# A change to a kernel

A Trainium2 kernel in raw Bass for eight cores. Each change is traced through the code before it is run; then its result is given, and at the end why.

## The inputs

From the reference program:

~~~python
kernel_name = 'mk_seq_postln_d1_jaxref_1024_7b060e'
def setup_inputs(seed: int = 0):
    np.random.seed(seed)
    _w = jnp.asarray
    def _L0_attn_setup():
        import jax, jax.numpy as jnp
        import numpy as np
        import math
        B, S, E, H = (2, 2048, 1024, 16)
        D = E // H
        WINDOW = 512
        EPS = 1e-05
        def _layernorm(x, gamma, beta):
            mu = jnp.mean(x, axis=-1, keepdims=True)
            var = jnp.var(x, axis=-1, keepdims=True)
            return (x - mu) * jax.lax.rsqrt(var + EPS) * gamma + beta
        key = jax.random.key(seed)
        ks = jax.random.split(key, 5)
        return {'x': jax.random.normal(ks[0], (B, S, E), jnp.float32), 'W_qkv': jax.random.normal(ks[1], (E, 3 * E), jnp.float32) * E ** (-0.5), 'b_qkv': jax.random.normal(ks[2], (3 * E,), jnp.float32) * 0.02, 'q_gamma': jnp.ones((D,), jnp.float32), 'q_beta': jnp.zeros((D,), jnp.float32), 'k_gamma': jnp.ones((D,), jnp.float32), 'k_beta': jnp.zeros((D,), jnp.float32), 'W_out': jax.random.normal(ks[3], (E, E), jnp.float32) * E ** (-0.5), 'b_out': jax.random.normal(ks[4], (E,), jnp.float32) * 0.02}
    _L0_attn_in = _L0_attn_setup()
    def _L0_ffn_setup():
        import jax, jax.numpy as jnp
        import numpy as np
        EPS_RMS = 1e-06
        EPS_ACT = 1e-05
        def simple_rms_norm(x):
            ms = jnp.mean(jnp.square(x), axis=-1, keepdims=True)
            return x * jax.lax.rsqrt(ms + EPS_RMS)
        def activation_quant(x):
            absmax = jnp.max(jnp.abs(jax.lax.stop_gradient(x)), axis=-1, keepdims=True)
            scale = 127.0 / jnp.clip(absmax, EPS_ACT, None)
            q = jnp.clip(jnp.round(x * scale), -128.0, 127.0) / scale
            return x + jax.lax.stop_gradient(q - x)
        key = jax.random.key(seed)
        k1, k2, k3 = jax.random.split(key, 3)
        B, S, D_IN, D_OUT = (8, 8192, 1024, 1024)
        x = jax.random.normal(k1, (B, S, D_IN), dtype=jnp.float32)
        w_int8 = jax.random.randint(k2, (D_OUT, D_IN), -128, 128, dtype=jnp.int32)
        weight_scale = jnp.float32(127.0 / 0.06)
        bias = jax.random.normal(k3, (D_OUT,), dtype=jnp.float32) * 0.01
        return {'x': x, 'w_int8': w_int8, 'weight_scale': weight_scale, 'bias': bias}
    _L0_ffn_in = _L0_ffn_setup()
    _d = {
        "L0_attn_x": _L0_attn_in["x"],
        "L0_attn_W_qkv": _L0_attn_in["W_qkv"],
        "L0_attn_b_qkv": _L0_attn_in["b_qkv"],
        "L0_attn_q_gamma": _L0_attn_in["q_gamma"],
        "L0_attn_q_beta": _L0_attn_in["q_beta"],
        "L0_attn_k_gamma": _L0_attn_in["k_gamma"],
        "L0_attn_k_beta": _L0_attn_in["k_beta"],
        "L0_attn_W_out": _L0_attn_in["W_out"],
        "L0_attn_b_out": _L0_attn_in["b_out"],
        "L0_ffn_w_int8": _L0_ffn_in["w_int8"],
        "L0_ffn_weight_scale": _L0_ffn_in["weight_scale"],
        "L0_ffn_bias": _L0_ffn_in["bias"],
    }
    _x0 = _d["L0_attn_x"]
    _d["L0_attn_x"] = jax.random.normal(jax.random.fold_in(jax.random.key(seed), 1), (8, 2048, 1024), dtype=_x0.dtype)
    del _x0
    return _d
~~~

## The kernel

This version passes the check below. Parts that the changes do not touch are left out, as marked.

~~~python
import numpy as np
import ml_dtypes
import contextlib
import math
import concourse.bass as bass
import concourse.mybir as mybir
from concourse.bass_utils import run_bass_kernel_spmd
F32 = mybir.dt.float32
BF16 = mybir.dt.bfloat16
I32 = mybir.dt.int32
AF = mybir.ActivationFunctionType
ALU = mybir.AluOpType
AX = mybir.AxisListType
BF16NP = ml_dtypes.bfloat16
S = 2048
E = 1024
H = 16
D = 64
NT = S // 128
NG = NT // 4
NP = NG * 8
ALPHA = 0.5
MAGIC = 12582912.0
DEN = 2.0 ** -60
NKEY = 63
FIRST = -3
FOLD = 6
TAIL = NT - 4
U_R4 = ([(4, 0, 0, 4)], "diag0")
U_R3 = ([(3, 0, 0, 4)], "far3")
U_R20 = ([(2, 0, 0, 3), (0, 384, 0, 1)], "far23")
U_R57 = ([(5, 0, 1, 3), (7, 384, 3, 1)], "diag03")
U_R16 = ([(1, 0, 0, 2), (6, 256, 2, 2)], "far1diag2")
U_R6 = ([(6, 256, 2, 2)], "diag2")
def units(g):
    return [U_R4, U_R57, U_R6] if g == 0 else [U_R4, U_R3, U_R20, U_R57, U_R16]
def base(p):
    return 3 * p if p < 8 else 24 + 5 * (p - 8)
def pv_units(s, j):
    out = []
    if 0 <= s < NP:
        out += [(s, i) for i in {3: [0, 1], 4: [2]}.get(j, [])]
    if 8 <= s - 1 < NP:
        out += [(s - 1, i) for i in {0: [3], 1: [4]}.get(j, [])]
    return out
def proj_tile(s):
    g, c = s // 8 - 1, s % 8
    return 4 * g + c if c < 4 and 0 <= g < NG - 1 else None
def ffn_tile(s):
    t = proj_tile(s - 4)
    return t
def chunk(s):
    return s + 3 if 0 <= s + 3 < NP else None
def v_units(s):
    return [(v, v // 8, v % 4, v % 8 // 4)
            for v in {-3: [], -2: [0, 1], -1: [2, 3]}.get(s, [s + 4]) if v < NP]
def build_nc():
    nc = bass.Bass("TRN2", target_bir_lowering=False)
    def dram(n, shape, dt_=F32):
        return nc.dram_tensor(n, shape, dt_, kind="ExternalInput").ap()
    d_x = dram("x", [S, E])
    d_xT = dram("xT", [NG, 128, 8, 512])
    d_wqk = dram("wqk", [8, 128, 8, 256])
    d_wv = dram("wv", [128, 8, E])
    d_wo = dram("wo", [128, 8, E])
    d_w8 = dram("w8", [128, 8, E], I32)
    d_cv = dram("cv", [128, 32])
    d_bo = dram("bo", [128, E])
    d_fb = dram("fb", [128, E])
    d_cb = dram("cb", [128, 896], BF16)
    d_pc = dram("pc", [128, 128])
    d_out = nc.dram_tensor("out", [S, E], F32, kind="ExternalOutput").ap()
    st = contextlib.ExitStack()
    with st:
        def sb(n, s, dt_):
            return st.enter_context(nc.sbuf_tensor(n, s, dt_)).ap()
        def ps(n, s, dt_):
            return st.enter_context(nc.psum_tensor(n, s, dt_)).ap()
        def sem(n):
            return st.enter_context(nc.semaphore(n))
        wqk = sb("wqk_s", [128, 8 * 8 * 256], BF16).rearrange("p (c k n) -> p c k n", k=8, n=256)
        wv = sb("wv_s", [128, 8 * E], BF16).rearrange("p (k n) -> p k n", n=E)
        wo = sb("wo_s", [128, 8 * E], BF16).rearrange("p (k n) -> p k n", n=E)
        wf = sb("wf_s", [128, 8 * E], BF16).rearrange("p (k n) -> p k n", n=E)
        xT = [sb("xT%d" % i, [128, 8 * 512], BF16).rearrange("p (k n) -> p k n", n=512)
              for i in range(2)]
        kT = sb("kT", [128, 8 * 1024], BF16).rearrange("p (c n) -> p c n", n=1024)
        qa = [sb("qa%d" % i, [128, 8 * 512], BF16).rearrange("p (c n) -> p c n", n=512)
              for i in range(2)]
        vt = sb("vt", [128, 8 * 8 * 192], BF16).rearrange("p (t c n) -> p t c n", c=8, n=192)
        pT = [sb("pT%d" % i, [128, 1024], BF16) for i in range(4)]
        xh_all = sb("xh", [128, 4 * E], F32)
        xh = [xh_all[:, i * E:(i + 1) * E] for i in range(4)]
        wst = [xh_all[:, i * 2048:(i + 1) * 2048] for i in range(2)]
        q8 = [sb("q8_%d" % i, [128, E], BF16) for i in range(2)]
        q8T = [sb("q8T%d" % i, [128, E], BF16) for i in range(2)]
        zb = [sb("zb%s" % n, [128, 512], BF16) for n in "qk"]
        sq = [sb("sq%s" % n, [128, 512], BF16) for n in "qk"]
        lnv = sb("lnv", [128, 1024], F32)
        nrm = sb("nrm", [128, 512], BF16)
        q8s = sb("q8s", [128, 512], BF16)
        bd = sb("bd", [128, 512], BF16)
        crep = sb("crep", [128, 512], BF16)
# ... lines 104 to 184 left out
        def half(ap, h):
            return ap[:, h * 512:(h + 1) * 512]
        def both(ap, c0, c1):
            return ap.rearrange("p (h n) -> p h n", n=512)[:, :, c0:c1]
        def sync_program(e):
            e.dma_start(out=cv, in_=d_cv).then_inc(s_const, 16)
# ... lines 191 to 198 left out
            for t in range(NT):
                if t < 4:
                    e.wait_ge(s_cen, 8)
                    e.wait_ge(s_cen2, 8)
                else:
                    if t - 4 < TAIL - 1:
                        e.wait_ge(s_out, t - 3)
                    else:
                        e.wait_ge(s_out2, 1)
                    e.dma_start(out=d_out[(t - 4) * 128:(t - 3) * 128, :], in_=xh[t % 4]
# ... lines 209 to 212 left out
            for t in range(NT - 4, NT):
                if t < NT - 1:
                    e.wait_ge(s_out2, t - TAIL + 2)
                else:
                    e.wait_ge(s_out, TAIL)
                e.dma_start(out=d_out[t * 128:(t + 1) * 128, :], in_=xh[t % 4]
# ... lines 219 to 221 left out
        def tensor_program(e):
            free = {}
            def take(bank):
                if bank in free:
                    e.wait_ge(*free[bank])
# ... lines 227 to 239 left out
            def var(n, i):
                take("d1")
                e.wait_ge(s_sq, 2 * n + i + 1)
                e.matmul(d1, blk, sq[i], start=True, stop=True).then_inc(s_var, 1)
                free["d1"] = (s_lnv, 2 * n + i + 1)
            def guard(n):
                take("d1")
                e.wait_ge(s_q8s, n + 1)
                e.wait_ge(s_bd, n + 1)
                for i in range(4):
                    m = e.matmul(d1[:, i * 128:(i + 1) * 128], q8s[:, i * 128:(i + 1) * 128],
                                 bd[:, i * 128:(i + 1) * 128], start=True, stop=True)
                m.then_inc(s_gd, 1)
                free["d1"] = (s_cr, n + 1)
            def shift(n):
                take("d1")
                for i in range(4):
                    m = e.matmul(d1[:, i * 128:(i + 1) * 128], crep[:, i * 128:(i + 1) * 128],
                                 id32, start=True, stop=True)
                m.then_inc(s_C, 1)
                free["d1"] = (s_qp, n + 1)
            def v(u, g, i, hf):
                take("d0")
                if u % 8 == 0:
                    e.wait_ge(s_xT[g % 2], 16 * (g // 2 + 1))
                if u % 4 == 0 and g == 0:
                    e.wait_ge(s_wv[hf], 16)
                for k in range(8):
                    m = e.matmul(d0, xT[g % 2][:, k, i * 128:(i + 1) * 128], half(wv[:, k], hf),
                                 start=(k == 0), stop=(k == 7))
                m.then_inc(s_V, 1)
                free["d0"] = (s_vev, u + 1)
            def proj(t, hf):
                g, i = t // 4, t % 4
                take("d0")
                e.wait_ge(s_at, 8 * g + 8)
                for k in range(8):
                    m = e.matmul(d0, qa[g % 2][:, k, i * 128:(i + 1) * 128], half(wo[:, k], hf),
                                 start=(k == 0), stop=(k == 7))
                m.then_inc(s_proj, 1)
                free["d0"] = (s_h, 2 * t + hf + 1)
            def ffn(t, hf):
                take("d0")
                e.wait_ge(s_q8e, t + 1)
                if t == 0:
                    e.wait_ge(s_w8, 16)
                for k in range(8):
                    m = e.matmul(d0, q8T[t % 2][:, k * 128:(k + 1) * 128], half(wf[:, k], hf),
                                 start=(k == 0), stop=(k == 7))
                m.then_inc(s_ffn, 1)
                free["d0"] = (s_y, 2 * t + hf + 1)
            def q8_transposes(t):
                take("d1")
                e.wait_ge(s_q8, t + 1)
                for k in range(8):
                    m = e.transpose(d1b[:, k * 128:(k + 1) * 128],
                                    q8[t % 2][:, k * 128:(k + 1) * 128], ident)
                m.then_inc(s_q8T, 1)
                free["d1"] = (s_q8e, t + 1)
            def scores(p, u):
                g, c = p // 8, p % 8
                k = base(p) + u
                if u == 0:
                    e.wait_ge(s_qp, p + 1)
                if k >= 2:
                    e.wait_ge(s_exp, k - 1)
                for r, col, q0, nq in units(g)[u][0]:
                    slot = (4 * g - 4 + r) % 8
                    for h in range(2):
                        m = e.matmul(sc[k % 2][:, h * 512 + col:h * 512 + col + nq * 128],
                                     kT[64 * h:64 * h + 64, c, slot * 128:(slot + 1) * 128],
                                     qa[g % 2][64 * h:64 * h + 64, c, q0 * 128:(q0 + nq) * 128],
                                     start=True, stop=True)
                m.then_inc(s_S, 1)
            def pv(p, u):
                g, c = p // 8, p % 8
                k = base(p) + u
                if u == 0:
                    if p:
                        e.wait_ge(s_at, p)
                    e.wait_ge(s_vev, 8 * g + 4 * (c // 4) + 4)
                e.wait_ge(s_pm, k + 1)
                pieces = units(g)[u][0]
                last_u = len(units(g)) - 1
                for i, (r, col, q0, nq) in enumerate(pieces):
                    slot = (4 * g - 4 + r) % 8
                    for h in range(2):
                        m = e.matmul(ov[h][:, q0 * 128:(q0 + nq) * 128],
                                     vt[:, slot, c, 64 * h:64 * h + 128],
                                     pT[k % 4][:, h * 512 + col:h * 512 + col + nq * 128],
                                     start=(u == 0), stop=(u == last_u and i == len(pieces) - 1))
                m.then_inc(s_pv, 1)
            e.wait_ge(s_const, 48)
            e.matmul(d0[:, 0:16], pc, cv[:, 8:24], start=True, stop=True).then_inc(s_bmm, 1)
            free["d0"] = (s_pre, 2)
            for s in range(FIRST, NP):
                n = chunk(s)
                tp, tf = proj_tile(s), ffn_tile(s)
                tq = proj_tile(s - 3)
                for j in range(5):
                    if 0 <= s < NP and j < len(units(s // 8)):
                        scores(s, j)
                    if n is not None and j < 2:
                        z(n, j)
                    if j == 0 and FIRST + 2 <= s <= 8:
                        e.wait_ge(s_cr, s + 2)
                        shift(s + 1)
                    if j == 2:
                        for vu in v_units(s):
                            v(*vu)
                    if j >= 3 and tp is not None:
                        proj(tp, j - 3)
                    if j >= 3 and tf is not None:
                        ffn(tf, j - 3)
                    for p, u in pv_units(s, j):
                        pv(p, u)
                    if j == 0 and tq is not None:
                        q8_transposes(tq)
                    if n is not None and 1 <= j <= 2:
                        var(n, j - 1)
                    if j == 3 and chunk(s - 1) is not None:
                        guard(n - 1 if n is not None else NP - 1)
                    if j == 4 and s >= 8 and chunk(s - 1) is not None:
                        e.wait_ge(s_cr, chunk(s - 1) + 1)
                        shift(chunk(s - 1))
                    if s == FOLD and j >= 3:
                        take("d0")
                        e.wait_ge(s_wo, 16)
                        for k in range(8):
                            m = e.matmul(d0, bvr[:, k, :], half(wo[:, k], j - 3),
                                         start=(k == 0), stop=(k == 7))
                        m.then_inc(s_bmm, 1)
                        free["d0"] = (s_bo, j - 2)
            def proj_part(bank, t, hf, ks):
                for k in ks:
                    m = e.matmul(bank, qa[1][:, k, (t % 4) * 128:(t % 4 + 1) * 128],
                                 half(wo[:, k], hf), start=(k == 0), stop=(k == 7))
                if k == 7:
                    m.then_inc(s_proj, 1)
            def ffn_tail(t, bank):
                e.wait_ge(s_q8e2, t - TAIL + 1)
                for hf in range(2):
                    for k in range(8):
                        m = e.matmul(half(bank, hf), q8T[t % 2][:, k * 128:(k + 1) * 128],
                                     half(wf[:, k], hf), start=(k == 0), stop=(k == 7))
                    m.then_inc(s_ffn, 1)
            def transposes_tail(t, bank):
                e.wait_ge(s_q8, t + 1)
                for k in range(8):
                    m = e.transpose(bank.bitcast(BF16)[:, k * 128:(k + 1) * 128],
                                    q8[t % 2][:, k * 128:(k + 1) * 128], ident)
                m.then_inc(s_q8T, 1)
            take("d1")
            e.wait_ge(s_at, NP - 1)
            proj_part(d1, TAIL, 0, range(7))
            for p, u in pv_units(NP, 0) + pv_units(NP, 1):
                pv(p, u)
            take("d0")
            proj_part(d0, TAIL, 1, range(7))
            e.wait_ge(s_at, NP)
            proj_part(d1, TAIL, 0, [7])
            proj_part(d0, TAIL, 1, [7])
            e.wait_ge(s_exp, base(NP))
            for hf in range(2):
                proj_part(half(sc[0], hf), TAIL + 1, hf, range(8))
            for hf in range(2):
# ... lines 406 to 423 left out
        def vector_program(e):
            step = [0]
            def mark(i):
                step[0] += 1
                i.then_inc(s_dv, 1)
            def centre(c):
                w = wst[c % 2].rearrange("p (s u) -> p s u", u=64)
                wm = wmean[c % 2]
                e.wait_ge(s_wst[c % 2], 16 * (c // 2 + 1))
                if c >= 2:
                    e.wait_ge(s_cen2, c - 1)
                mark(e.tensor_reduce(out=wm, in_=w, axis=AX.X, op=ALU.add))
                e.wait_ge(s_dv, step[0])
                e.tensor_single_scalar(out=wm, in_=wm, scalar=1.0 / 64, op=ALU.mult
                                       ).then_inc(s_wm, 1)
                e.wait_ge(s_wm, c + 1)
                e.tensor_tensor(
                    out=wqk[:, c, 0:4].rearrange("p k (s u) -> p (k s) u", u=64),
                    in0=w[:, 0:16], in1=wm[:, 0:16].rearrange("p (s u) -> p s u", u=1)
                    .broadcast_to([128, 16, 64]), op=ALU.subtract).then_inc(s_cen, 1)
            def scale_q(n):
                e.wait_ge(s_rstd, n + 1)
                e.tensor_mul(nrm, zb[0], half(lnv, 0)).then_inc(s_nq, 1)
            def queries(n):
                g, c = n // 8, n % 8
                e.wait_ge(s_nq, n + 1)
                if n:
                    e.wait_ge(s_gd, n)
                e.tensor_scalar(out=q8s, in0=nrm, scalar1=gq8, scalar2=bq8,
                                op0=ALU.mult, op1=ALU.add).then_inc(s_q8s, 1)
                e.wait_ge(s_q8s, n + 1)
                if g >= 2:
                    e.wait_ge(s_proj, 8 * (g - 1))
                mark(e.tensor_scalar(out=qa[g % 2][:, c, :], in0=q8s, scalar1=gk, scalar2=None,
                                     op0=ALU.mult))
            def keys(n):
                g, c = n // 8, n % 8
                e.wait_ge(s_q8s, n + 1)
                e.tensor_mul(nrm, zb[1], half(lnv, 1)).then_inc(s_nk, 1)
                e.wait_ge(s_nk, n + 1)
                if n >= 16:
                    e.wait_ge(s_S, base(n - 7))
                slot = (4 * g) % 8
                e.tensor_scalar(out=kT[:, c, slot * 128:(slot + 4) * 128], in0=nrm,
                                scalar1=ALPHA, scalar2=None, op0=ALU.add).then_inc(s_kp, 1)
            def guard_max(n):
                dv = d1.rearrange("p (s u) -> p s u", u=64)
                e.wait_ge(s_gd, n + 1)
                if n < 8:
                    mark(e.tensor_reduce(out=gmax[:, 0:2], in_=dv[:, 0:2, 0:1], axis=AX.X,
                                         op=ALU.max, negate=True))
                    mark(e.tensor_reduce(out=gmax[:, 2:8], in_=dv[:, 2:8, 0:NKEY], axis=AX.X,
                                         op=ALU.max, negate=True))
                else:
                    mark(e.tensor_reduce(out=gmax, in_=dv[:, :, 0:NKEY], axis=AX.X, op=ALU.max,
                                         negate=True))
                e.wait_ge(s_dv, step[0])
                if n:
                    e.wait_ge(s_C, n)
                else:
                    e.wait_ge(s_pre, 2)
                e.tensor_tensor(
# ... lines 486 to 489 left out
            def shift_queries(n):
                q = qa[n // 8 % 2][:, n % 8, :]
                e.wait_ge(s_C, n + 1)
                e.tensor_add(q, d1, q).then_inc(s_qp, 1)
            def v_evict(u, g, i, hf):
                e.wait_ge(s_V, u + 1)
                dst = vt[:, (4 * g + i) % 8, 4 * hf:4 * hf + 4, :].rearrange(
                    "p c (s u) -> p c s u", u=64)
                e.tensor_copy(out=dst[:, :, 0:3:2, :],
                              in_=d0.rearrange("p (c s u) -> p c s u", s=2, u=64)
                              ).then_inc(s_vev, 1)
            def attn_out(p):
                g, c = p // 8, p % 8
                e.wait_ge(s_rec, p + 1)
                for h in range(2):
                    r = slice(64 * h, 64 * h + 64)
                    m = e.tensor_mul(qa[g % 2][r, c, :], ov[h][r, :], rec[r, :])
                    if h == 0:
                        mark(m)
                    else:
                        m.then_inc(s_at, 1)
            def h_evict(t, hf):
                L = stats[t % 4]
                e.wait_ge(s_proj, 2 * t + hf + 1)
                if hf == 0:
                    e.wait_ge(s_xb, t + 1)
                h = half(xh[t % 4], hf)
                e.tensor_add(h, d0, h).then_inc(s_h, 1)
                e.wait_ge(s_h, 2 * t + hf + 1)
                mark(e.bn_stats(out=L[:, 6 * hf:6 * hf + 6], in_=h))
                if hf == 1:
                    e.wait_ge(s_dv, step[0])
                    e.bn_aggr(out=L[:, 12:14], in_=L[:, 0:12]).then_inc(s_mv, 1)
            def first_norm(t):
                L = stats[t % 4]
                e.wait_ge(s_r1, t + 1)
                e.tensor_scalar(out=L[:, 23:24], in0=L[:, 12:13], scalar1=L[:, 14:15],
                                scalar2=-1.0, op0=ALU.mult, op1=ALU.mult).then_inc(s_mr, 1)
                e.tensor_scalar(out=L[:, 15:16], in0=L[:, 13:14], scalar1=L[:, 14:15],
                                scalar2=L[:, 14:15], op0=ALU.mult, op1=ALU.mult
                                ).then_inc(s_ms, 1)
            def abs_max(t):
                L, x1 = stats[t % 4], xh[t % 4]
                e.wait_ge(s_x1, t + 1)
                mark(e.tensor_reduce(out=L[:, 17:18], in_=x1, axis=AX.X, op=ALU.max,
                                     apply_absolute_value=True))
            def quant_scales(t):
                L = stats[t % 4]
                e.wait_ge(s_r2, t + 1)
                e.wait_ge(s_dv, step[0])
                mark(e.tensor_scalar(out=L[:, 18:19], in0=L[:, 17:18], scalar1=L[:, 16:17],
                                     scalar2=1e-5, op0=ALU.mult, op1=ALU.max))
                e.wait_ge(s_dv, step[0])
                mark(e.reciprocal(out=L[:, 19:20], in_=L[:, 18:19]))
                mark(e.tensor_scalar(out=L[:, 21:22], in0=L[:, 18:19], scalar1=wsr,
                                     scalar2=1.0 / 127, op0=ALU.mult, op1=ALU.mult))
                e.wait_ge(s_dv, step[0] - 1)
                mark(e.tensor_scalar(out=L[:, 20:21], in0=L[:, 19:20], scalar1=L[:, 16:17],
                                     scalar2=127.0, op0=ALU.mult, op1=ALU.mult))
            def quantise(t):
                L, x1 = stats[t % 4], xh[t % 4]
                e.wait_ge(s_dv, step[0])
                if t:
                    e.wait_ge(s_q8, t)
                if t >= 2:
                    e.wait_ge(s_q8T, t - 1)
                for hf in range(2):
                    e.wait_ge(s_dv, step[0])
                    mark(e.tensor_scalar(out=qtmp, in0=half(x1, hf), scalar1=L[:, 20:21],
                                         scalar2=MAGIC, op0=ALU.mult, op1=ALU.add))
                    e.wait_ge(s_dv, step[0])
                    m = e.tensor_scalar(out=half(q8[t % 2], hf), in0=qtmp, scalar1=MAGIC,
                                        scalar2=None, op0=ALU.subtract)
                    if hf == 0:
                        mark(m)
                    else:
                        m.then_inc(s_q8, 1)
            def q8T_evict(t):
                e.wait_ge(s_q8T, t + 1)
                if t >= 2:
                    e.wait_ge(s_ffn, 2 * (t - 1))
                e.tensor_copy(out=q8T[t % 2], in_=d1b).then_inc(s_q8e, 1)
            def y_evict(t, hf):
                L = stats[t % 4]
                e.wait_ge(s_ffn, 2 * t + hf + 1)
                if hf == 0:
                    e.wait_ge(s_xf, t + 1)
                y = half(xh[t % 4], hf)
                e.scalar_tensor_tensor(out=y, in0=d0, scalar=L[:, 21:22], in1=y,
                                       op0=ALU.mult, op1=ALU.add).then_inc(s_y, 1)
                e.wait_ge(s_y, 2 * t + hf + 1)
                mark(e.bn_stats(out=L[:, 6 * hf:6 * hf + 6], in_=y))
                if hf == 1:
                    e.wait_ge(s_dv, step[0])
                    e.bn_aggr(out=L[:, 12:14], in_=L[:, 0:12]).then_inc(s_mv2, 1)
            def second_norm(t):
                L, y = stats[t % 4], xh[t % 4]
                e.wait_ge(s_r3, t + 1)
                e.tensor_scalar(out=y, in0=y, scalar1=L[:, 12:13], scalar2=L[:, 14:15],
                                op0=ALU.subtract, op1=ALU.mult).then_inc(s_out, 1)
            mark(e.memset(eps5, 1e-5))
            mark(e.memset(eps6, 1e-6))
            mark(e.memset(lden, math.log(DEN)))
            e.wait_ge(s_const, 48)
            mark(e.tensor_scalar(out=hv[:, 0:2], in0=cv[:, 0:2], scalar1=0.125, scalar2=None,
                                 op0=ALU.mult))
            mark(e.scalar_tensor_tensor(out=kap, in0=gk, scalar=-ALPHA, in1=cv[:, 3:4],
                                        op0=ALU.mult, op1=ALU.add))
            e.wait_ge(s_dv, step[0])
            mark(e.tensor_scalar(out=hv[:, 6:8], in0=cv[:, 5:7], scalar1=gk, scalar2=None,
                                 op0=ALU.mult))
            e.tensor_scalar(out=hv[:, 8:10], in0=cv[:, 5:7], scalar1=kap, scalar2=None,
                            op0=ALU.mult).then_inc(s_pre, 1)
            e.wait_ge(s_bmm, 1)
            e.tensor_copy(out=bqk, in_=d0[:, 0:16]).then_inc(s_pre, 1)
            centre(0)
            for s in range(FIRST, NP):
                m1, m2 = chunk(s - 1), chunk(s - 2)
                tp, tf = proj_tile(s), ffn_tile(s)
                tb, tc, tq, to = (proj_tile(s - 1), proj_tile(s - 2), proj_tile(s - 3),
                                  ffn_tile(s - 1))
                if m1 is not None:
                    scale_q(m1)
                if s > 8 and m2 is not None:
                    shift_queries(m2)
                if m1 is not None:
                    queries(m1)
                    keys(m1)
                if s <= 8 and m2 is not None:
                    shift_queries(m2)
                if 1 <= s <= 8:
                    attn_out(s - 1)
                if tq is not None:
                    q8T_evict(tq)
                if s + 4 < 8:
                    centre(s + 4)
                if tc is not None:
                    quant_scales(tc)
                    quantise(tc)
                if to is not None and chunk(s) is not None:
                    second_norm(to)
                for vu in v_units(s):
                    v_evict(*vu)
                if s > 8:
                    attn_out(s - 1)
                if to is not None and chunk(s) is None:
                    second_norm(to)
                if tb is not None:
                    first_norm(tb)
                for hf in range(2):
                    if tp is not None:
                        h_evict(tp, hf)
                    if tf is not None:
                        y_evict(tf, hf)
                    if s == FOLD:
                        if hf == 0:
                            e.wait_ge(s_rep, 32)
                        e.wait_ge(s_bmm, 2 + hf)
                        e.tensor_add(half(bo, hf), d0, half(bo, hf)).then_inc(s_bo, 1)
                    if hf == 0 and m1 is not None:
                        guard_max(m1)
                if tb is not None:
                    abs_max(tb)
                if s == -1:
                    e.tensor_copy(out=bvr, in_=cv[:, 24:32].rearrange("p (k u) -> p k u", u=1)
                                  .broadcast_to([128, 8, 128])).then_inc(s_pre, 1)
            def statistics(t, ready):
                L = stats[t % 4]
                for hf in range(2):
                    mark(e.bn_stats(out=L[:, 6 * hf:6 * hf + 6], in_=half(xh[t % 4], hf)))
                e.wait_ge(s_dv, step[0])
                e.bn_aggr(out=L[:, 12:14], in_=L[:, 0:12]).then_inc(ready, 1)
            def h_tail(t, bank):
                e.wait_ge(s_proj, 2 * t + 2)
                e.wait_ge(s_xb, t + 1)
                e.tensor_add(xh[t % 4], bank, xh[t % 4]).then_inc(s_h, 2)
                e.wait_ge(s_h, 2 * t + 2)
            def y_tail(t, bank):
                e.wait_ge(s_ffn, 2 * t + 2)
                e.wait_ge(s_xf, t + 1)
                e.scalar_tensor_tensor(out=xh[t % 4], in0=bank, scalar=stats[t % 4][:, 21:22],
                                       in1=xh[t % 4], op0=ALU.mult, op1=ALU.add
                                       ).then_inc(s_y, 2)
                e.wait_ge(s_y, 2 * t + 2)
                statistics(t, s_mv2)
            def quant_tail(t):
                abs_max(t)
                quant_scales(t)
                quantise(t)
            attn_out(NP - 1)
            e.wait_ge(s_xb, TAIL + 1)
            for hf in range(2):
                h = half(xh[TAIL % 4], hf)
                e.wait_ge(s_proj, 2 * TAIL + hf + 1)
                e.tensor_add(h, [d1, d0][hf], h).then_inc(s_h, 1)
            e.wait_ge(s_h, 2 * TAIL + 2)
            statistics(TAIL, s_mv)
            h_tail(TAIL + 1, sc[0])
            first_norm(TAIL)
            statistics(TAIL + 1, s_mv)
            quant_tail(TAIL)
            h_tail(TAIL + 2, sc[1])
            first_norm(TAIL + 1)
            statistics(TAIL + 2, s_mv)
            quant_tail(TAIL + 1)
            h_tail(TAIL + 3, sc[0])
# ... lines 696 to 703 left out
            y_tail(TAIL + 3, sc[0])
            second_norm(TAIL + 3)
        def scalar_program(e):
            step = [0]
            def mark(i):
                step[0] += 1
                i.then_inc(s_ac, 1)
            def z_evict(n, i):
                e.wait_ge(s_z, 2 * n + i + 1)
                if n:
                    e.wait_ge(s_nk if i else s_nq, n)
                else:
                    e.wait_ge(s_pre, 2)
                col = 8 * i + n % 8
                e.activation(out=zb[i], in_=d0, func=AF.Identity, bias=bqk[:, col:col + 1]
                             ).then_inc(s_zb, 1)
            def ln_var(n, i):
                e.wait_ge(s_var, 2 * n + i + 1)
                e.activation(out=half(lnv, i), in_=d1, func=AF.Ln, bias=eps5).then_inc(s_lnv, 1)
            def exp_unit(p, u):
                k = base(p) + u
                e.wait_ge(s_S, k + 1)
                if k >= 4:
                    e.wait_ge(s_pv, k - 3)
                if units(p // 8)[u] is U_R6:
                    e.activation(out=both(pT[k % 4], 256, 512), in_=both(sc[k % 2], 256, 512),
                                 func=AF.Exp).then_inc(s_exp, 1)
                else:
                    e.activation(out=pT[k % 4], in_=sc[k % 2], func=AF.Exp).then_inc(s_exp, 1)
            def denominators(p):
                e.wait_ge(s_pv, base(p + 1))
                if p:
                    e.wait_ge(s_at, p)
                mark(e.activation(out=rec[0:64, :], in_=ov[0][64:128, :], func=AF.Ln,
                                  scale=DEN))
                mark(e.activation(out=rec[64:128, :], in_=ov[1][0:64, :], func=AF.Ln,
                                  scale=DEN))
                e.wait_ge(s_ac, step[0])
                e.activation(out=rec, in_=rec, func=AF.Exp, bias=lden, scale=-1.0).then_inc(s_rec, 1)
            def rstd(L, c_in, c_out, eps, ready):
                mark(e.activation(out=L[:, 22:23], in_=L[:, c_in:c_in + 1], func=AF.Ln, bias=eps))
                e.wait_ge(s_ac, step[0])
                e.activation(out=L[:, c_out:c_out + 1], in_=L[:, 22:23], func=AF.Exp, scale=-0.5
                             ).then_inc(ready, 1)
            def first_norm(t):
                L, x1 = stats[t % 4], xh[t % 4]
                e.wait_ge(s_mr, t + 1)
                e.activation(out=x1, in_=x1, func=AF.Identity, bias=L[:, 23:24],
                             scale=L[:, 14:15]).then_inc(s_x1, 1)
            def rstd1(t):
                e.wait_ge(s_mv, t + 1)
                rstd(stats[t % 4], 13, 14, eps5, s_r1)
            def rms(t):
                e.wait_ge(s_ms, t + 1)
                rstd(stats[t % 4], 15, 16, eps6, s_r2)
            def rstd2(t):
                e.wait_ge(s_mv2, t + 1)
                rstd(stats[t % 4], 13, 14, eps5, s_r3)
            for s in range(FIRST, NP):
                n = chunk(s)
                tb, to = proj_tile(s - 1), ffn_tile(s - 1)
                if s >= 0:
                    exp_unit(s, 0)
                if 1 <= s <= 8:
                    denominators(s - 1)
                if n is not None:
                    z_evict(n, 0)
                if to is not None and n is not None:
                    rstd2(to)
                if s >= 0:
                    exp_unit(s, 1)
                if n is not None:
                    z_evict(n, 1)
                    ln_var(n, 0)
                if tb is not None:
                    rstd1(tb)
                if s > 8:
                    denominators(s - 1)
                if s >= 0:
                    exp_unit(s, 2)
                if to is not None and n is None:
                    rstd2(to)
                if n is not None:
                    ln_var(n, 1)
                if s >= 8:
                    exp_unit(s, 3)
                if n is not None:
                    e.wait_ge(s_lnv, 2 * n + 2)
                    e.activation(out=lnv, in_=lnv, func=AF.Exp, scale=-0.5).then_inc(s_rstd, 1)
                if tb is not None:
                    first_norm(tb)
                if s >= 8:
                    exp_unit(s, 4)
                if tb is not None:
                    rms(tb)
            def q8T_tail(t, bank):
                e.wait_ge(s_q8T, t + 1)
                e.wait_ge(s_ffn, 2 * (t - 1))
                e.copy(out=q8T[t % 2], in_=bank.bitcast(BF16)).then_inc(s_q8e2, 1)
            denominators(NP - 1)
            rstd2(TAIL - 1)
            for t in [TAIL, TAIL + 1]:
                rstd1(t)
                first_norm(t)
                rms(t)
            q8T_tail(TAIL, ov[0])
            rstd1(TAIL + 2)
            first_norm(TAIL + 2)
            rms(TAIL + 2)
            q8T_tail(TAIL + 1, ov[1])
            rstd1(TAIL + 3)
            rstd2(TAIL)
            first_norm(TAIL + 3)
            rms(TAIL + 3)
            q8T_tail(TAIL + 2, ov[0])
            rstd2(TAIL + 1)
            q8T_tail(TAIL + 3, ov[1])
            rstd2(TAIL + 2)
            rstd2(TAIL + 3)
        def gpsimd_program(e):
            def square(n, i):
                e.wait_ge(s_zb, 2 * n + i + 1)
                if n:
                    e.wait_ge(s_var, 2 * n + i - 1)
                e.tensor_mul(sq[i], zb[i], zb[i]).then_inc(s_sq, 1)
            def centre(c):
                w = wst[c % 2].rearrange("p (s u) -> p s u", u=64)
                wm = wmean[c % 2]
                e.wait_ge(s_wm, c + 1)
                e.tensor_tensor(
                    out=wqk[:, c, 4:8].rearrange("p k (s u) -> p (k s) u", u=64),
                    in0=w[:, 16:32], in1=wm[:, 16:32].rearrange("p (s u) -> p s u", u=1)
                    .broadcast_to([128, 16, 64]), op=ALU.subtract).then_inc(s_cen2, 1)
            def mask(p, u):
                k = base(p) + u
                t = pT[k % 4]
                how = units(p // 8)[u][1]
                far, diag = masks[:, 0:128], masks[:, 256:384]
                e.wait_ge(s_exp, k + 1)
                def on(c0, c1, m):
                    w = c1 - c0
                    mb = m.rearrange("p (h n) -> p h n", h=1).broadcast_to([128, 2, w])
                    return e.tensor_mul(both(t, c0, c1), both(t, c0, c1), mb)
                if how == "diag0":
                    m = on(0, 128, diag)
                elif how == "far3":
                    m = on(384, 512, far)
                elif how == "far23":
                    m = on(256, 512, masks[:, 0:256])
                elif how == "far1diag2":
                    m = on(128, 384, masks[:, 128:384])
                elif how == "diag2":
                    m = on(256, 384, diag)
                else:
                    on(0, 128, diag)
                    m = on(384, 512, diag)
                m.then_inc(s_pm, 1)
            def guard_keys(n):
                g, c = n // 8, n % 8
                e.wait_ge(s_kp, n + 1)
                if n:
                    e.wait_ge(s_gd, n)
                src = kT[:, c, :].rearrange("p (i n) -> p i n", n=128)
                at = [((4 * g + i - 1) % 8 if g or i else 0) for i in range(4)]
                for h in range(2):
                    dst = bd.rearrange("p (i n) -> p i n", n=128)[:, :, 64 * h:64 * h + NKEY]
                    for i0, i1 in [(0, 1), (1, 4)]:
                        m = e.tensor_scalar(out=dst[:, i0:i1, :],
                                            in0=src[:, at[i0]:at[i0] + i1 - i0, 0:NKEY],
                                            scalar1=gkh[h], scalar2=kaph[h],
                                            op0=ALU.mult, op1=ALU.add)
                m.then_inc(s_bd, 1)
            def add_bias(t, row, ready):
                e.tensor_add(xh[t % 4], xh[t % 4], row).then_inc(ready, 1)
            e.dma_start(out=xT[0], in_=d_xT[0]).then_inc(s_xT[0], 16)
            e.memset(vt[:, :, :, 64:128], 1.0)
            e.wait_ge(s_pre, 1)
            for h in range(2):
                col = bd.rearrange("p (i n) -> p i n", n=128)[:, :, 64 * h + 63:64 * h + 64]
                m = e.tensor_copy(out=col, in_=kaph[h].rearrange("p (i u) -> p i u", u=1)
                                  .broadcast_to([128, 4, 1]))
            m.then_inc(s_pl, 1)
            e.wait_ge(s_pl, 1)
            centre(0)
            for s in range(FIRST, NP):
                n, m1 = chunk(s), chunk(s - 1)
                if s == -3:
                    e.dma_start(out=wv[:, :, 0:512], in_=d_wv[:, :, 0:512]).then_inc(s_wv[0], 16)
                if s == -1:
                    e.dma_start(out=wv[:, :, 512:E], in_=d_wv[:, :, 512:E]).then_inc(s_wv[1], 16)
                    e.dma_start(out=xT[1], in_=d_xT[1]).then_inc(s_xT[1], 16)
                if s == 3:
                    e.dma_start(out=bo, in_=d_bo).then_inc(s_rep, 16)
                    e.dma_start(out=fb, in_=d_fb).then_inc(s_rep, 16)
                    e.dma_start(out=wo, in_=d_wo).then_inc(s_wo, 16)
                if s == 5:
                    e.dma_start(out=wf, in_=d_w8).then_inc(s_w8, 16)
                tx, tg = proj_tile(s + 1), proj_tile(s - 2)
                if s >= 5 and s % 8 == 5 and s // 8 + 2 < NG:
                    g = s // 8 + 2
                    e.wait_ge(s_V, 8 * (g - 2) + 8)
                    e.wait_ge(s_z, 16 * (g - 2) + 16)
                    e.dma_start(out=xT[g % 2], in_=d_xT[g]).then_inc(s_xT[g % 2], 16)
                for j in range(5):
                    if n is not None and 1 <= j <= 2:
                        square(n, j - 1)
                    if j == 4 and s + 4 < 8:
                        centre(s + 4)
                    if j == 2 and m1 is not None:
                        guard_keys(m1)
                    if 0 <= s < NP and j < len(units(s // 8)):
                        mask(s, j)
                    if j == 3 and tx is not None:
                        if tx == 0:
                            e.wait_ge(s_bo, 2)
                        e.wait_ge(s_xh[tx % 4], 16 * (tx // 4 + 1))
                        add_bias(tx, bo, s_xb)
                    if j == 3 and tg is not None:
                        if tg == 0:
                            e.wait_ge(s_rep, 32)
                        e.wait_ge(s_q8, tg + 1)
                        add_bias(tg, fb, s_xf)
            def bias_tail(t):
                e.wait_ge(s_xh[t % 4], 16 * (t // 4 + 1))
                add_bias(t, bo, s_xb)
            def x1_tail(t):
                e.wait_ge(s_q8, t + 1)
                add_bias(t, fb, s_xf)
            def norm_tail(t):
                L, y = stats[t % 4], xh[t % 4]
                e.wait_ge(s_r3, t + 1)
                e.tensor_scalar(out=y, in0=y, scalar1=L[:, 12:13], scalar2=L[:, 14:15],
                                op0=ALU.subtract, op1=ALU.mult).then_inc(s_out2, 1)
            bias_tail(TAIL)
            norm_tail(TAIL - 1)
            bias_tail(TAIL + 1)
            bias_tail(TAIL + 2)
            bias_tail(TAIL + 3)
            x1_tail(TAIL)
            x1_tail(TAIL + 1)
            norm_tail(TAIL)
            x1_tail(TAIL + 2)
            norm_tail(TAIL + 1)
            x1_tail(TAIL + 3)
            norm_tail(TAIL + 2)
        with nc.Block() as block:
            @block.sync
            def _(e):
                sync_program(e)
            @block.tensor
            def _(e):
                tensor_program(e)
            @block.vector
            def _(e):
                vector_program(e)
            @block.scalar
            def _(e):
                scalar_program(e)
            @block.gpsimd
            def _(e):
                gpsimd_program(e)
    return nc
def constants():
    i = np.arange(128)
    far = (i[:, None] > i[None, :]).astype(np.float32)
    diag = (i[:, None] <= i[None, :]).astype(np.float32)
    eye = np.eye(128, dtype=np.float32)
    blk = (i[:, None] // 64 == i[None, :] // 64).astype(np.float32) / 64
    cb = np.concatenate([eye, eye / 32, blk, far, far, diag, diag], axis=1).astype(BF16NP)
    return cb, eye - blk
def kernel(L0_attn_x, L0_attn_W_qkv, L0_attn_b_qkv, L0_attn_q_gamma,
           L0_attn_q_beta, L0_attn_k_gamma, L0_attn_k_beta, L0_attn_W_out,
# ... lines 976 to 982 left out
    for i, a in enumerate([L0_attn_q_gamma, L0_attn_q_beta, L0_attn_k_gamma, L0_attn_k_beta]):
        cv[:, i] = np.tile(np.asarray(a, np.float32), 2)
# ... lines 985 to 988 left out
    def by_partition(a):
        return np.ascontiguousarray(a.reshape(8, 128, E).transpose(1, 0, 2))
    com = {
        "wqk": np.ascontiguousarray(
# ... lines 993 to 998 left out
        "bo": np.tile(np.asarray(L0_attn_b_out, np.float32), (128, 1)),
        "fb": np.tile(np.asarray(L0_ffn_bias, np.float32), (128, 1)),
# ... lines 1001 to 1003 left out
    in_maps = [dict(com, x=np.ascontiguousarray(x[i]), xT=np.ascontiguousarray(
        x[i].reshape(NG, 512, 8, 128).transpose(0, 3, 2, 1))) for i in range(8)]
    res = run_bass_kernel_spmd(nc, in_maps, core_ids=list(range(8)))
    return np.stack([np.asarray(r["out"], dtype=np.float32)
                     for r in res.results], axis=0)
~~~

## The check

Each version is built for the chip and then run in the instruction-level simulator with its race detector on. The run must end, and the outputs must be finite and agree with the reference within bounds. A version can fail by a data race, a semaphore race, a deadlock, NaN or inf, wrong values, a read of memory that it has not written, or a refusal by the build. The simulator fills memory that was never written with NaN and refuses most reads of bytes that still belong to an earlier tile.

## Change 1, to the kernel above

~~~diff
--- before.py
+++ after.py
@@ -43,12 +43,15 @@
     if 8 <= s - 1 < NP:
         out += [(s - 1, i) for i in {0: [3], 1: [4]}.get(j, [])]
     return out
+PROJ = {8: 0, 10: 1, 11: 2, 13: 3, 16: 4, 18: 5, 19: 6, 21: 7, 24: 8, 26: 9, 27: 10, 28: 11}
+FFN = {(12, 3): 0, (14, 3): 1, (15, 3): 2, (17, 3): 3, (20, 3): 4, (22, 3): 5, (23, 3): 6,
+       (25, 3): 7, (29, 0): 8, (29, 3): 9, (30, 3): 10, (31, 3): 11}
 def proj_tile(s):
-    g, c = s // 8 - 1, s % 8
-    return 4 * g + c if c < 4 and 0 <= g < NG - 1 else None
-def ffn_tile(s):
-    t = proj_tile(s - 4)
-    return t
+    return PROJ.get(s)
+def ffn_halves(s, j):
+    return [(t, j - j0) for (s0, j0), t in FFN.items() if s0 == s and 0 <= j - j0 < 2]
+def ffn_tiles(s):
+    return [t for (s0, j0), t in FFN.items() if s0 == s]
 def chunk(s):
     return s + 3 if 0 <= s + 3 < NP else None
 def v_units(s):
@@ -334,8 +337,7 @@
             free["d0"] = (s_pre, 2)
             for s in range(FIRST, NP):
                 n = chunk(s)
-                tp, tf = proj_tile(s), ffn_tile(s)
-                tq = proj_tile(s - 3)
+                tp, tq = proj_tile(s), proj_tile(s - 3)
                 for j in range(5):
                     if 0 <= s < NP and j < len(units(s // 8)):
                         scores(s, j)
@@ -349,8 +351,8 @@
                             v(*vu)
                     if j >= 3 and tp is not None:
                         proj(tp, j - 3)
-                    if j >= 3 and tf is not None:
-                        ffn(tf, j - 3)
+                    for th in ffn_halves(s, j):
+                        ffn(*th)
                     for p, u in pv_units(s, j):
                         pv(p, u)
                     if j == 0 and tq is not None:
@@ -605,9 +607,7 @@
             centre(0)
             for s in range(FIRST, NP):
                 m1, m2 = chunk(s - 1), chunk(s - 2)
-                tp, tf = proj_tile(s), ffn_tile(s)
-                tb, tc, tq, to = (proj_tile(s - 1), proj_tile(s - 2), proj_tile(s - 3),
-                                  ffn_tile(s - 1))
+                tp, tb, tc, tq = [proj_tile(s - i) for i in range(4)]
                 if m1 is not None:
                     scale_q(m1)
                 if s > 8 and m2 is not None:
@@ -621,26 +621,32 @@
                     attn_out(s - 1)
                 if tq is not None:
                     q8T_evict(tq)
+                for th in ffn_halves(s, 0):
+                    y_evict(*th)
                 if s + 4 < 8:
                     centre(s + 4)
+                for th in ffn_halves(s, 1):
+                    y_evict(*th)
                 if tc is not None:
                     quant_scales(tc)
                     quantise(tc)
-                if to is not None and chunk(s) is not None:
-                    second_norm(to)
+                if chunk(s) is not None:
+                    for to in ffn_tiles(s - 1):
+                        second_norm(to)
                 for vu in v_units(s):
                     v_evict(*vu)
                 if s > 8:
                     attn_out(s - 1)
-                if to is not None and chunk(s) is None:
-                    second_norm(to)
+                if chunk(s) is None:
+                    for to in ffn_tiles(s - 1):
+                        second_norm(to)
                 if tb is not None:
                     first_norm(tb)
                 for hf in range(2):
                     if tp is not None:
                         h_evict(tp, hf)
-                    if tf is not None:
-                        y_evict(tf, hf)
+                    for th in ffn_halves(s, 3 + hf):
+                        y_evict(*th)
                     if s == FOLD:
                         if hf == 0:
                             e.wait_ge(s_rep, 32)
@@ -761,15 +767,16 @@
                 rstd(stats[t % 4], 13, 14, eps5, s_r3)
             for s in range(FIRST, NP):
                 n = chunk(s)
-                tb, to = proj_tile(s - 1), ffn_tile(s - 1)
+                tb = proj_tile(s - 1)
                 if s >= 0:
                     exp_unit(s, 0)
                 if 1 <= s <= 8:
                     denominators(s - 1)
                 if n is not None:
                     z_evict(n, 0)
-                if to is not None and n is not None:
-                    rstd2(to)
+                if n is not None:
+                    for to in ffn_tiles(s - 1):
+                        rstd2(to)
                 if s >= 0:
                     exp_unit(s, 1)
                 if n is not None:
@@ -781,8 +788,9 @@
                     denominators(s - 1)
                 if s >= 0:
                     exp_unit(s, 2)
-                if to is not None and n is None:
-                    rstd2(to)
+                if n is None:
+                    for to in ffn_tiles(s - 1):
+                        rstd2(to)
                 if n is not None:
                     ln_var(n, 1)
                 if s >= 8:
~~~

### Trace

1. The diff, in order.
   - `PROJ` and `FFN` tables replace the formulas for `proj_tile` and `ffn_tile`; `ffn_halves(s, j)` and `ffn_tiles(s)` are new.
   - TensorE: `ffn` (bank d0, s_ffn, q8T) is issued through `ffn_halves(s, j)`. `tq = proj_tile(s - 3)` keeps its form.
   - VectorE: `tb, tc, tq` keep their form. `y_evict` (d0, xh, stats, s_y) moves to `ffn_halves`, with two new positions for j = 0 and 1. `second_norm` loops over `ffn_tiles(s - 1)`.
   - ScalarE: `rstd2` loops over `ffn_tiles(s - 1)`.
   - GpSimd and sync text is untouched, but GpSimd reads `proj_tile(s + 1)` and `proj_tile(s - 2)`. No buffer is added.

2. Names. NT = 16, NG = 4, NP = 32. The printed uses of `ffn_tile`, `tf` and the old `to` in the three loops are all replaced. `FFN` lists tiles 0..11 in ascending order, so `ffn_tiles(29)` gives [8, 9]. Every j in the tables lies in 0..4. The tail assumes tiles 0..11 are projected and fed forward in the loop, with tile 11's second norm on GpSimd. FFN of 11 is at s=31, so its norm would fall at s=32, outside the loop; `norm_tail(TAIL - 1)` still owns it.

3. Bank d0: do VectorE and ScalarE drain it in the order TensorE fills it? Projection steps {8,10,11,13,16,18,19,21,24,26,27,28} and FFN steps {12,14,15,17,20,22,23,25,29,30,31} are disjoint. FOLD is s=6, clear of both. At s=29 `ffn(8, 0)` and `ffn(8, 1)` sit at j=0,1, where z would run, but `chunk(29)` is None (32 is not below NP), and `v_units(29)` is empty because 33 is not below 32. So d0 at s=29 goes ffn(8,0), ffn(8,1), ffn(9,0), ffn(9,1). VectorE evicts in that order. `take("d0")` waits s_h 24 first (proj(11,1) at s=28), then s_y 17, 18, 19. Counts equal `2 * t + hf + 1` exactly.

4. Can s=29 deadlock, with `y_evict(8, ...)` ahead of `attn_out(28)` on VectorE?
   - TensorE j=0: scores(29,0) needs s_qp 30, from `shift_queries(29)` at s=28. ffn(8,0) needs s_q8e 9, from s=27. pv(28,3) needs its mask from GpSimd's s=28. `q8_transposes(9)` needs s_q8 10 (quantise(9) at s=28) and s_qp 31 (`shift_queries(30)`, early in VectorE's s=29).
   - VectorE: `q8T_evict(9)` needs s_q8T 10 and s_ffn 16 (tile 7, s=25); then y_evict(8,0) needs s_ffn 17 and s_xf 9 (GpSimd s=26).
   - TensorE j=1: scores(29,1) needs exp of unit (28,4), which needs pv(28,0), issued at s=28. ffn(8,1) needs s_y 17. Then y_evict(8,1) proceeds, and pv(28,4) follows on TensorE.
   - VectorE then runs quant_scales(10) (s_r2 11, from ScalarE's end of s=28), quantise(10), and attn_out(28) needing s_rec 29, which needs pv(28,4) at j=1.
   - TensorE j=3: ffn(9,0) needs s_q8e 10 and s_y 18, both earlier; pv(29,0) needs s_at 29.
   No edge points backwards.

5. Rest of s=29. `guard(31)` at j=3 takes d1 after s_q8e 10; VectorE does y_evict(9,0), guard_max(31), y_evict(9,1). TensorE issues ffn(9,0), guard(31), ffn(9,1) needing s_y 19, then shift(31) needing s_cr 32. The orders agree. guard_max is partly unprinted, but its place is unchanged. `abs_max(11)` needs s_x1 12: ScalarE's first_norm(11) sits after exp(29,3), which needs pv(28,4). That is available.

6. s=30 and s=31. `q8_transposes(10)` takes d1 after s_qp 32, from `shift_queries(31)`, which opens VectorE's s=30. q8T_evict(10) overwrites q8T[0] after s_ffn 18, so tile 8 has finished. ffn(10,0) at j=3 waits s_q8e 11. ScalarE runs rstd2(8), rstd2(9) with s_mv2 9 and 10, both raised at s=29; VectorE then runs second_norm(8), second_norm(9) on s_r3 9 and 10. At s=31, transposes(11) needs s_q8 12, from quantise(11) at s=30, whose s_r2 12 came from rms(11) at s=29. q8T_evict(11) needs s_ffn 20, tile 9.

7. Is qa overwritten before a delayed projection reads it? `queries(16)` is at s=14 and waits `s_proj` 8; proj(3) is now at s=13, and h_evict(3,1) already met that count. `queries(24)` at s=22 waits s_proj 16; proj(7) is at s=21. Tiles 8..11 use qa[0], which is never refilled. One step later for tile 3 or 7 would have closed a cycle; here it stays open.

8. xh and x reloads. GpSimd's add_bias for tile t runs one step before its projection and waits for a load behind tile t−4's output.
   - Tile 4: bias at s=15, norm(0) at s=13. Tile 5: 17 against 15. Tile 6: 18 against 16. Tile 7: 20 against 18.
   - Tile 8: 23 against 21. Tile 9: 25 against 23. Tile 10: 26 against 24. Tile 11: 27 against 26.
   - Tail tiles 12, 13, 14: norms at 30, 30, 31; tile 15 follows GpSimd's norm of 11.
   s_out counts stay in tile order. The sync lines between store and reload are partly left out and unchanged. The s_xf waits: tiles 9, 10, 11 get fb at s=28, 29, 30, before y_evict at 29, 30, 31.

9. q8 and q8T early on. q8T_evict(2) at s=14 waits s_ffn 2 (s=12); (3) at s=16 waits 4 (s=14); (5) at s=21 waits 8 (tile 3, s=17); (7) at s=24 waits 12 (s=22). quantise(2) at s=13 waits s_q8T 1 (s=11); quantise(11) at s=30 waits 10 (s=29). New transpose steps such as s=16 and s=24 find d1 last freed by s_qp of the chunk shifted at the top of VectorE's same step.

10. stats and same-engine hazards. The Trainium skill says consecutive VectorE instructions do not make a read-after-write safe without a semaphore. For moved y_evict(8), L[:,21:22] comes from quant_scales(8) at s=26, followed by `s_dv` waits in quantise. y reads in second_norm follow s_y waits, and L[:,12:14] arrives through s_mv2 and s_r3. L of tile t+4 is first written at steps 16, 18, 19, 21, 24, 26, 27, 28, each after tile t's norm.

11. Two norms per step and s=13. second_norm(0) at s=13 waits s_r3 1; ScalarE reaches rstd2(0) after z_evict(16,0), whose z takes d0 on s_y 2, from s=12. VectorE ahead of it needs only transposes(1) and s_r2 3, from s=12. This closes.

12. Tail. d0 is freed by s_y 24 and d1 by s_q8e 12, both from VectorE's s=31. s_proj is 24, s_ffn 24, s_q8 12, s_q8T 12, as before the change, so the tail's printed counts fit; its unprinted lines are unchanged.

13. Weighing. No fault was met. The riskiest new access is y_evict(8, hf) early in VectorE's s=29, reading d0 before attn_out(28); it closes because `ffn` at j=0,1 precedes pv(28,4) and `take("d0")` waits the matching s_y. The forecast is a pass.

Verdict before the run: it passes the check (chance of passing: 92 in 100).

### Result

The version passed the check.

## Why change 1 passed

A near version deadlocked:

~~~text
DeadlockException: Deadlock detected!
simulate(): machine quiescent with 5 timeline(s) still parked — deadlock:
  Core 0: DVE waits for PE, PE waits for ACT, ACT waits for DVE.
  Core 0: DVE is stuck at I-4309 (EventSemaphore, just before kernel.py:464): proj_done (Sem126) is 6 and must be >= 8. PE I-1629 (Matmult, kernel.py:285) would add 1, but comes 26 instructions after I-1603, where PE is stuck; 25 more instructions would add to it.
[cut]
~~~

From that version to this one:

~~~diff
--- before.py
+++ after.py
@@ -44,7 +44,7 @@
         out += [(s - 1, i) for i in {0: [3], 1: [4]}.get(j, [])]
     return out
-PROJ = {8: 0, 10: 1, 12: 2, 14: 3, 16: 4, 18: 5, 20: 6, 22: 7, 24: 8, 25: 9, 27: 10, 28: 11}
-FFN = {(11, 3): 0, (13, 3): 1, (15, 3): 2, (17, 3): 3, (19, 3): 4, (21, 3): 5, (23, 3): 6,
-       (26, 3): 7, (29, 0): 8, (29, 3): 9, (30, 3): 10, (31, 3): 11}
+PROJ = {8: 0, 10: 1, 11: 2, 13: 3, 16: 4, 18: 5, 19: 6, 21: 7, 24: 8, 26: 9, 27: 10, 28: 11}
+FFN = {(12, 3): 0, (14, 3): 1, (15, 3): 2, (17, 3): 3, (20, 3): 4, (22, 3): 5, (23, 3): 6,
+       (25, 3): 7, (29, 0): 8, (29, 3): 9, (30, 3): 10, (31, 3): 11}
 def proj_tile(s):
     return PROJ.get(s)
@@ -53,9 +53,4 @@
 def ffn_tiles(s):
     return [t for (s0, j0), t in FFN.items() if s0 == s]
-def bias_tile(s, j):
-    if (s, j) == (28, 2):
-        return TAIL - 1
-    t = PROJ.get(s + 1) if j == 3 else None
-    return None if t == TAIL - 1 else t
 def chunk(s):
     return s + 3 if 0 <= s + 3 < NP else None
@@ -912,5 +907,5 @@
                 if s == 5:
                     e.dma_start(out=wf, in_=d_w8).then_inc(s_w8, 16)
-                tg = proj_tile(s - 2)
+                tx, tg = proj_tile(s + 1), proj_tile(s - 2)
                 if s >= 5 and s % 8 == 5 and s // 8 + 2 < NG:
                     g = s // 8 + 2
@@ -927,6 +922,5 @@
                     if 0 <= s < NP and j < len(units(s // 8)):
                         mask(s, j)
-                    tx = bias_tile(s, j)
-                    if tx is not None:
+                    if j == 3 and tx is not None:
                         if tx == 0:
                             e.wait_ge(s_bo, 2)
~~~

The tightest place is the `qa` refill. In `queries`, `if g >= 2: e.wait_ge(s_proj, 8 * (g - 1))` makes `queries(16)`, issued on VectorE at s=14, wait for 8, so tiles 0 to 3 must already be projected. This version has `13: 3`: both halves of tile 3 are issued at s=13, and `h_evict(3, 1)` has seen the eighth increment before VectorE enters s=14. `21: 7` does the same for `queries(24)` at s=22, which waits for 16.

The near version had `14: 3`. Its message shows VectorE stuck at "6 and must be >= 8": tiles 0 to 2 give 6. The next `proj` increment it needs is I-1629, behind I-1603, where PE is parked. The code supplies the other edges, likely as follows. `z_evict(17, 1)` waits `s_nk` 17, raised by `keys(16)`, which follows the stuck `queries(16)`. PE waits for that eviction to free d0, probably in `v` at j=2, ahead of `proj(3, 0)` at j=3. The message names the engine cycle but not ACT's or PE's semaphore.

The rule comes from the code and the message: on these in-order programs, the producer of a count must not sit behind work that needs the waiter's later instructions. The near version's `22: 7` has the same shape, not run that far.

On a chip. No chip run of this version is shown, and a pass in the simulator leaves that open.

The trace in hindsight. Step 7 decided it: "One step later for tile 3 or 7 would have closed a cycle" is what the near version shows for tile 3. Step 13 ranked `y_evict(8, hf)` as riskier; the near version does not test that.

Step 11 is false in "VectorE ahead of it needs only transposes(1) and s_r2 3": at s=13 `scale_q(15)` also waits `s_rstd` 16, `shift_queries(14)` waits `s_C` 15, `queries(15)` waits `s_gd` 15, and `quantise(2)` waits `s_q8` 2 and `s_q8T` 1. The conclusion stands.

Steps 5, 8 and 12 rested partly on left-out lines of `guard_max`, the sync program and the tail; the pass settles those doubts for the simulator.

To carry over. When work is rescheduled by a step table, find each fixed wait on its counter (here `s_proj` before a `qa` refill) and check that the last needed producer is issued a step earlier, not behind work that depends on the waiter.
